# A change to a kernel

A Trainium2 kernel in raw Bass. Each change is traced through the code before it is run; then its result is given, and at the end why.

## The inputs

From the reference program:

~~~python
kernel_name = 'mk_adj_ffn_d2_adj_r2_eb9c73'
~~~

The reference program's inputs, by name, type and shape:

~~~text
x: float32 [4096, 128]
adj: float32 [4096, 4096]
L0_gnn_W: float32 [128, 128]
L0_gnn_b: float32 [128]
L0_ffn_W_in: float32 [128, 644]
L0_ffn_conv_w: float32 [384, 4]
L0_ffn_conv_b: float32 [384]
L0_ffn_dt_bias: float32 [4]
L0_ffn_A_log: float32 [4]
L0_ffn_D: float32 [4]
L0_ffn_norm_w: float32 [256]
L0_ffn_W_out: float32 [256, 128]
L0_ffn_W_lin: float32 [128, 128]
L0_ffn_b_lin: float32 [128]
L1_gnn_x2: float32 [4096, 128]
L1_gnn_eps1: float32 [1]
L1_gnn_eps2: float32 [1]
L1_gnn_W1: float32 [3, 128, 128]
L1_gnn_b1: float32 [3, 128]
L1_gnn_W2: float32 [3, 128, 128]
L1_gnn_b2: float32 [3, 128]
L1_gnn_Wm: float32 [128, 256]
L1_gnn_bm: float32 [128]
L1_ffn_Wr: float32 [128, 8]
L1_ffn_br: float32 [8]
L1_ffn_W1: float32 [8, 128, 128]
L1_ffn_b1: float32 [8, 128]
L1_ffn_g1: float32 [8, 128]
L1_ffn_be1: float32 [8, 128]
L1_ffn_m1: float32 [8, 128]
L1_ffn_v1: float32 [8, 128]
L1_ffn_W2: float32 [8, 128, 128]
L1_ffn_b2: float32 [8, 128]
L1_ffn_g2: float32 [8, 128]
L1_ffn_be2: float32 [8, 128]
L1_ffn_m2: float32 [8, 128]
L1_ffn_v2: float32 [8, 128]
L1_ffn_Wo: float32 [8, 128, 128]
L1_ffn_bo: float32 [8, 128]
~~~

## The kernel

This version passes the check below. Parts that the changes do not touch are left out, as marked.

~~~python
from contextlib import ExitStack
import concourse.bass as bass
from concourse import mybir
ALU = mybir.AluOpType
ACT = mybir.ActivationFunctionType
AX_X = mybir.AxisListType.X
F32 = mybir.dt.float32
F16 = mybir.dt.float16
BF16 = mybir.dt.bfloat16
T = 4096
D = 128
P = 128
NT = T // P
BT = 512
NB = T // BT
C = BT // P
GJ = 2
G = NT // GJ
SLOTS = 8
NBUF = 4
DI, DS, NH, HD = 256, 64, 4, 64
TAPS = 4
E = 8
LN_EPS, RMS_EPS, BN_EPS = 1e-5, 1e-5, 1e-3
KINDS = ["V" * 16, "VVVVHHVVHHHVVHHH", "H" * 16]
AHEAD = 4
EXPERT_FILL = (0, 1, 1, 0, 1, 0, 1, 1, 1, 0)
EARLY = G - 4
LEAD = 4
NBUF0, LEAD0 = 8, 6
SPLITS = [sum(k == "V" for k in kinds) for kinds in KINDS]
assert all(n % NBUF == 0 for n in SPLITS)
def saved0(i, hi=G):
    return sum(KINDS[1][q] == "H" for q in range(i, hi, NBUF0))
SAVED1 = SPLITS[1] // NBUF
_WIDTHS = [
# ... lines 37 to 51 left out
PARAMS = _at
def ts(i, n):
    return bass.ts(i, n)
def wait(eng, sem, value):
    if isinstance(value, int) and value <= 0:
        return
    eng.wait_ge(sem, value)
def build(nc, x_in, x2_in, adj_in, par_in, out):
    with ExitStack() as ctx:
        def sb(name, shape):
            return ctx.enter_context(nc.sbuf_tensor(name, shape, F32))
        def sbt(name, shape, dtype):
            return ctx.enter_context(nc.sbuf_tensor(name, shape, dtype))
        def bank(name):
            return ctx.enter_context(nc.psum_tensor(name, [P, BT], F32))
        def sem(name):
            return ctx.enter_context(nc.semaphore(name))
# ... lines 69 to 108 left out
        xbc = sb("xbc", [P, 3, TAPS - 1 + BT])
# ... lines 110 to 113 left out
        cs = wide[0:DS, 5]
        CH = C * NH
# ... lines 116 to 120 left out
        rest = sb("rest", [CH, P])
        mid = sbt("mid", [CH, P], BF16)
        rows = sbt("rows", [P, P], BF16)
# ... lines 124 to 129 left out
        dece = sb("dece", [P, 3, CH])
# ... lines 131 to 134 left out
        y = [sb(f"y{i}", [P, DI]) for i in range(2)]
        y2 = [sb(f"y2{i}", [P, DI]) for i in range(2)]
        y_t = [sb(f"y_t{i}", [P, DI]) for i in range(2)]
        ssq = sb("ssq", [P, C])
        msq = sb("msq", [P, C])
        rms = sb("rms", [P, C])
        state = sb("state", [DS, DI])
        lg = sb("lg", [P, 3, C, E])
        red = sb("red", [P, 3, C])
        gate = sb("gate", [P, C, E])
        gate_t = colsum[0:E, :]
        h1 = [wide[:, 3 + i] for i in range(2)]
        h2 = [wide[:, 5 + i] for i in range(2)]
        def pc(name, lo=0, hi=None, rows=P):
            a, b = COL[name]
            return par[0:rows, a + lo:(a + hi if hi is not None else b)]
        def as_halves(t):
            return t[:].bitcast(F16).rearrange("p t (k d) -> p t k d", k=2)
        sup16, feat16 = as_halves(sup), as_halves(feat)
        ring16 = ring[:].bitcast(F16).rearrange("p s j (k t) -> p s (j k) t", k=2).rearrange("p s (k j) t -> p s k j t", k=2)
        saved_halves = nc.dram_tensor("saved_halves", (NB, G, P, GJ, BT), F32, kind="Internal").ap()
# ... lines 156 to 161 left out
        b2, b3, b4, b5, b6, b7 = (bank(f"b{i}_ps") for i in range(2, 8))
# ... lines 163 to 180 left out
        consts_set = sem("consts_set")
# ... lines 182 to 192 left out
        p1 = {n: sem("p1_" + n) for n in names1}
# ... lines 194 to 197 left out
        def hold(engine):
            at = len(holds)
            holds.append(at)
            o = spare[:, at:at + 1]
            if engine is nc.gpsimd:
                engine.tensor_tensor(o, neg_half[:, 0:1], neg_half[:, 1:2], ALU.add)
            else:
                engine.tensor_copy(o, neg_half[:, 0:1])
        def x2_part(k, e):
            s = slice(2 * k, 2 * k + 2)
            split = feat16.rearrange("p (s e j) k d -> p s e j k d", e=2, j=GJ)[:, s, e]
            return x2_stage[:, e, :, s, :].rearrange("p j s d -> p s j d"), split[:, :, :, 0, :], split[:, :, :, 1, :]
        def counted(ph, b, q, kinds):
            before = sum(NB * sum(k in kinds for k in KINDS[i]) for i in range(ph))
            return before + b * sum(k in kinds for k in KINDS[ph]) + sum(k in kinds for k in KINDS[ph][:q + 1])
        def strip_loaded(ph, b, q):
            return 16 * ((ph * NB + b) * (G // SLOTS) + q // SLOTS + 1)
        def wait_strip_freed(eng, ph, b, q):
            if KINDS[ph][q] == "H":
                wait(eng, adj_used, counted(ph, b, q, "H"))
            else:
                wait(eng, lo_done, counted(ph, b, q, "V"))
        def wait_block_used(eng, ph, b):
            last = KINDS[ph][-1]
            wait(eng, split_used if last == "V" else adj_used, counted(ph, b, G - 1, last))
        def split_index(q):
            return KINDS[1][:q].count("V")
        def buffer(ph, q):
            if ph == 0:
                n = q % NBUF0
                return halves[:, n] if n < NBUF else halves0[:, n - NBUF]
            return halves[:, split_index(q) % NBUF]
        def whole(ap):
            return ap.rearrange("p k j t -> p (k j t)").bitcast(F32).rearrange("p (j t) -> p j t", j=GJ)
        def wait_saved(eng, ph, b, q):
            if ph == 0:
                i = q % NBUF0
                if saved0(i):
                    wait(eng, saved[i], 16 * (b * saved0(i) + saved0(i, q)))
            else:
                k = split_index(q)
                if isinstance(b, int) and b == 0 and k < NBUF and saved0(k):
                    wait(eng, saved[k], 16 * NB * saved0(k))
                wait(eng, saved_later[k % NBUF], 16 * (b * SAVED1 + k // NBUF))
        def make_hi(act, ph, b, lo, hi):
            for q in range(lo, hi):
                if KINDS[ph][q] == "H":
                    continue
                wait(act, adj_loaded[q % SLOTS], strip_loaded(ph, b, q))
                wait(act, split_used, counted(ph, b, q, "V") - (NBUF0 if ph == 0 else NBUF))
                wait_saved(act, ph, b, q)
                nc.scalar.activation(buffer(ph, q)[:, 0], ring[:, q % SLOTS], ACT.Copy).then_inc(hi_done, 1)
        def make_lo(dve, ph, b, lo, hi):
            for q in range(lo, hi):
                if KINDS[ph][q] == "H":
                    continue
                wait(dve, hi_done, counted(ph, b, q, "V"))
                dve.tensor_tensor(buffer(ph, q)[:, 1], ring[:, q % SLOTS], buffer(ph, q)[:, 0],
                                  ALU.subtract).then_inc(lo_done, 1)
        block = ctx.enter_context(nc.Block())
        @block.sync
        def _(sp):
            def free(ph, b, q):
                wait_strip_freed(sp, ph, b, q)
                if ph == 0 and KINDS[1][q] == "H":
                    sp.dma_start(saved_halves[b, q], whole(buffer(0, q))).then_inc(saved[q % NBUF0], 16)
                if ph == 1 and KINDS[1][q] == "V" and q >= AHEAD:
                    keep(b, q)
            def keep(b, q):
                wait_strip_freed(sp, 1, b, q)
                sp.dma_start(saved_halves[b, q], whole(buffer(1, q))).then_inc(saved_later[split_index(q) % NBUF], 16)
            def load(ph, b):
                first = isinstance(b, int) and b == 0
                for q in range(G):
# ... lines 272 to 277 left out
                    if KINDS[ph][q] == "V":
                        sp.dma_start(ring[:, q % SLOTS], adj_in[b, q]).then_inc(adj_loaded[q % SLOTS], 16)
                    else:
                        if ph == 1 and first:
                            wait(sp, saved[q % NBUF0], 16 * saved0(q % NBUF0, q + 1))
                        sp.dma_start(ring[:, q % SLOTS], saved_halves[b, q]).then_inc(adj_loaded[q % SLOTS], 16)
                    if ph == 1 and AHEAD <= q < 2 * AHEAD:
                        keep(b, q - AHEAD)
                    if ph == 0 and first and q == 0:
                        for j in range(GJ):
                            sp.dma_start(x2_stage[:, 1, j], x2_in[1, j]).then_inc(x2_loaded[1], 16)
            for j in range(GJ):
                sp.dma_start(x2_stage[:, 0, j], x2_in[0, j]).then_inc(x2_loaded[0], 16)
            for ph in range(3):
# ... lines 292 to 304 left out
        def _(pe):
            def mm(o, l, r, start=True, stop=True, **k):
                return nc.tensor.matmul(o, l, r, start=start, stop=stop, **k)
            def adjacency(ph, b, lo, hi, halved, free_sem):
                for q in range(lo, hi):
                    if q == 0:
# ... lines 311 to 324 left out
            def transposes(src, dst, n, done):
                for c in range(n):
                    ins = nc.tensor.transpose(dst[:, c * P:(c + 1) * P], src(c), ident)
                ins.then_inc(done, 1)
# ... lines 329 to 351 left out
            def degrees(a):
                wait(pe, p0["colsum"], a + 1)
                wait(pe, p0["deg"], a)
                for c in range(C):
                    ins = mm(b5[:, c:c + 1], colsum[:, c * P:(c + 1) * P], share[:])
                ins.then_inc(p0["deg_ps"], 1)
            def turn(b):
                wait(pe, ln_norm, 4 * (b + 1))
                wait(pe, p0["xt_sb"], b)
                transposes(lambda c: xhat[:, c, :], tr_ps, C, p0["xt_ps"])
            def support(b):
                wait(pe, p0["xt_sb"], b + 1)
                wait(pe, p0["sup"], b)
                for c in range(C):
                    ins = mm(b3[:, c * D:(c + 1) * D], xhat_t[:, c * P:(c + 1) * P], pc("g0_w"))
                ins.then_inc(p0["sup_ps"], 1)
            def mlp(a, l):
                if l == 0:
                    wait(pe, p0["z_sb"], a + 1)
                wait(pe, p0["h"], 3 * a + l)
                mm(b2[:], pc("mlp2_w", l * D, (l + 1) * D), z_t[:] if l == 0 else hid[l - 1][:]).then_inc(p0["mlp_ps"], 1)
            def merge(a):
                wait(pe, p0["h"], 3 * a + 3)
                wait(pe, p0["mg"], a)
                for c in range(C):
                    ins = mm(b4[:, c * D:(c + 1) * D], hid[2][:, c * P:(c + 1) * P], pc("wm", D, 2 * D))
                ins.then_inc(p0["mg_ps"], 1)
# ... lines 379 to 429 left out
            def chunk_scores(a, c):
                n = C * a + c
                wait(pe, p1["act"], 4 * a + 4)
                wait(pe, p1["xT"], n)
                if c == 0:
                    wait(pe, p1["tap"], 3 * a + 3)
                cc = slice(c * P, (c + 1) * P)
                for k in range(2):
                    nc.tensor.transpose(b4[:, k * P:(k + 1) * P], xs[k][:, cc], ident)
                nc.tensor.transpose(b4[:, DI:DI + DS], bs[:, cc], pc("ident", 0, DS, rows=DS)).then_inc(p1["xT_ps"], 1)
                wait(pe, p1["ee"], n)
                wait(pe, p1["dec"], a + 1)
                wait(pe, p1["dece"], 2 * a + 2)
                wait(pe, p1["rows"], 3 * a + 3)
                hc = slice(c * NH, (c + 1) * NH)
                mm(b5[:].rearrange("p (h l) -> p h l", h=NH), ident16[:], barred[:].unsqueeze(1).broadcast_to([P, NH, P]),
                   stop=False, skip_group_check=True)
                mm(b5[:].rearrange("p (h l) -> p h l", h=NH), rows[:], unpick[:, hc].unsqueeze(2).broadcast_to([P, NH, P]),
                   start=False, stop=False, skip_group_check=True)
                for h in range(NH):
                    ins = mm(b5[:, h * P:(h + 1) * P], pick[:, c * NH + h:c * NH + h + 1].broadcast_to([P, P]), rows[:],
                             start=False, stop=(h == NH - 1), skip_group_check=True)
                ins.then_inc(p1["rb_ps"], 1)
                wait(pe, p1["m"], n)
                mm(b2[:, 0:P], bs[:, cc], cs[:, cc]).then_inc(p1["gt_ps"], 1)
            def chunk_outputs(a, c):
                n = C * a + c
                i = c % 2
                cc = slice(c * P, (c + 1) * P)
                wait(pe, p1["xdd"], n + 1)
                wait(pe, p1["st"], n)
                mm(b3[0:DS, 0:DI], xt[i][:, DI:DI + DS], xdd[i][:]).then_inc(p1["st_ps"], 1)
                wait(pe, p1["y"], n)
                wait(pe, p1["zs"], 2 * a + 2)
                for k in range(2):
                    mm(b6[:, k * P:(k + 1) * P], xs[k][:, cc], skip_d[:, k, :], start=k == 0, stop=False,
                       skip_group_check=True)
                wait(pe, p1["m"], n + 1)
                wait(pe, p1["xdt"], n + 1)
                for h in range(NH):
                    mm(b6[:, h * HD:(h + 1) * HD], decay[i][:, h, :], xdt[i][:, h * HD:(h + 1) * HD],
                       start=False, stop=False, skip_group_check=True)
                mm(b6[:, DI:2 * DI], cs[:, cc], state[:], start=False, stop=True, skip_group_check=True).then_inc(p1["y_ps"], 1)
            def chunk_turn(a, c):
                n = C * a + c
                wait(pe, p1["y2"], n + 1)
                wait(pe, p1["yT"], n)
                for k in range(2):
                    ins = nc.tensor.transpose(b7[:, k * P:(k + 1) * P], y2[c % 2][:, k * P:(k + 1) * P], ident)
                ins.then_inc(p1["yT_ps"], 1)
            def chunk_project(a, c):
                n = C * a + c
                wait(pe, p1["yT"], n + 1)
                wait(pe, p1["x2"], n)
                for k in range(2):
                    ins = mm(tr_ps[:, 0:D], y_t[c % 2][:, k * P:(k + 1) * P], w_ol[:, k, :], start=(k == 0), stop=(k == 1))
                ins.then_inc(p1["o_ps"], 1)
            def iter1(b, here, before):
                a = b - 1
                seam = isinstance(b, int) and b == NB
                def fill(lo, hi):
                    if here:
                        adjacency(1, b, lo, hi, sup16, p1["z_sb"])
                    elif seam:
                        for q in range(lo, min(hi, EARLY)):
                            pe.wait_ge(p1["flo"], q // 2 + 1)
                            adjacency(2, 0, q, q + 1, feat16, None)
# ... lines 497 to 508 left out
                if before:
# ... lines 510 to 512 left out
                        ins = mm(b5[:, c * NH:(c + 1) * NH], xhat_t[:, c * P:(c + 1) * P],
                                 pc("w_in", 2 * DI + 2 * DS, 2 * DI + 2 * DS + NH))
                    ins.then_inc(p1["dtraw_ps"], 1)
                    wait(pe, p1["m"], C * a)
                    wait(pe, p1["st"], C * a)
                    wait(pe, p1["xT"], C * a)
                    for k, bk in enumerate((b2, b3, b4)):
                        mm(bk[:], pc("w_in", DI + k * P, DI + (k + 1) * P), xhat_t[:]).then_inc(p1["proj_ps"], 1)
                fill(6, 7)
                if before:
                    wait(pe, p1["y"], C * a)
                    wait(pe, p1["x1"], C * b)
                    for c in range(C):
# ... lines 526 to 530 left out
                if before:
                    wait(pe, p1["da"], b)
                    mm(b5[:, CH:2 * CH], tri[:], da[:]).then_inc(p1["cums_ps"], 1)
                fill(8, 9)
                if before:
                    wait(pe, p1["cols"], b)
                    acum = cols[:, 0, :, :].rearrange("p c h -> p (c h)")
                    mm(b5[:, 2 * CH:3 * CH], pc("last"), acum).then_inc(p1["end_ps"], 1)
                    nc.tensor.transpose(b5[0:CH, P:2 * P], acum, ident).then_inc(p1["rowT_ps"], 1)
                fill(9, 12)
                if before:
                    chunk_scores(a, 0)
                fill(12, 13)
                if before:
                    chunk_scores(a, 1)
                    chunk_outputs(a, 0)
                    chunk_scores(a, 2)
                    chunk_outputs(a, 1)
                    chunk_turn(a, 0)
                    chunk_scores(a, 3)
                    chunk_outputs(a, 2)
                    chunk_turn(a, 1)
                    chunk_project(a, 0)
# ... lines 554 to 571 left out
            def expert_in(a, e):
                n = E * a + e
                wait(pe, p2["h1"], n - 1 if e else n)
                bk = (b4, b5)[e % 2]
                if e == 0:
                    wait(pe, p2["xt_lo"], a + 1)
                mm(bk[:], ew1_16[:, e, 0], xt16[:, 0], start=True, stop=False)
                mm(bk[:], ew1_16[:, e, 1], xt16[:, 0], start=False, stop=False)
                mm(bk[:], ew1_16[:, e, 0], xt16[:, 1], start=False, stop=True).then_inc(p2["w1_ps"], 1)
            def expert_mid(a, e):
                n = E * a + e
                wait(pe, p2["h1"], n + 1)
                wait(pe, p2["h2"], n)
                mm(b6[:], pc("ew2", e * D, (e + 1) * D), h1[e % 2][:]).then_inc(p2["w2_ps"], 1)
            def expert_out(a, e):
                n = E * a + e
                wait(pe, p2["h2"], n + 1)
                wait(pe, p2["acc"], C * n)
                for c in range(C):
                    ins = mm(b7[:, c * D:(c + 1) * D], h2[e % 2][:, c * P:(c + 1) * P], pc("ewo", e * D, (e + 1) * D))
                ins.then_inc(p2["wo_ps"], 1)
# ... lines 593 to 595 left out
                def fill(n):
                    nonlocal at
                    if here:
                        adjacency(2, b, at, at + n, feat16, p2["z_sb"])
                        at += n
# ... lines 601 to 650 left out
        def _(act):
            A = nc.scalar.activation
            ew = COL["ew1"][0]
            act.dma_start(x[:, 0:C, :], x_in[:, 0:C, :]).then_inc(x_loaded, 16)
            def split_x2(k):
                for e in range(2):
                    act.wait_ge(x2_loaded[e], 32)
                    src, hi, _ = x2_part(k, e)
                    A(hi, src, ACT.Copy).then_inc(x2_hi, 1)
# ... lines 660 to 670 left out
            def mean(a):
                wait(act, p0["acc"], a + 1)
                wait(act, p0["mlp_ps"], 3 * a)
                A(z_t[:], acc_ps[:], ACT.Identity, scale=gain[:, 1:2]).then_inc(p0["z_sb"], 1)
            def turned(b):
                wait(act, p0["xt_ps"], b + 1)
                wait(act, p0["sup_ps"], b)
                A(xhat_t[:], tr_ps[:], ACT.Copy).then_inc(p0["xt_sb"], 1)
            def layer(a, l):
                wait(act, p0["mlp_ps"], 3 * a + l + 1)
                if l == 2:
                    wait(act, p0["mg_ps"], a)
                A(hid[l][:], b2[:], ACT.Relu, bias=pc("mlp2_b", l, l + 1)).then_inc(p0["h"], 1)
            def support(a):
                wait(act, p0["dis"], 5 * a + 5)
                wait(act, p0["sx"], 2 * a)
                wait(act, p0["slo"], a)
                for c in range(C):
                    A(fresh[:, c, :], sup[:, 4 * a + c, :], ACT.Copy, scale=dis[:, ts(4 * a + c, 1)]).then_inc(p0["s32"], 1)
                wait(act, p0["s32"], 4 * a + 4)
                A(sup16[:, ts(a, C), 0, :], fresh[:], ACT.Copy).then_inc(p0["shi"], 1)
# ... lines 692 to 698 left out
            def iter0(b):
                mean(b - 1)
                turned(b)
                make_hi(act, 0, b, LEAD0, 8)
                layer(b - 1, 0)
                make_hi(act, 0, b, 8, 12)
                layer(b - 1, 1)
                make_hi(act, 0, b, 12, 14)
                support(b - 1)
                make_hi(act, 0, b, 14, G)
                layer(b - 1, 2)
# ... lines 710 to 724 left out
            def next_halves(a):
                wait(act, l2_norm, 4 * a + 4)
                A(feat16[:, ts(a, C), 0, :], fresh[:], ACT.Copy).then_inc(p1["fhi"], 1)
            def iter1(b, here, upcoming):
                a = b - 1
                def hi(lo, hi):
                    make_hi(act, *here, lo, hi)
                wait_block_used(act, 1, a)
                wait(act, p1["zt_ps"], 4 * a)
                if isinstance(b, int) and b == 1:
                    wait(act, p0["mlp_ps"], 3 * NB)
                A(z_t[:], acc_ps[:], ACT.Copy).then_inc(p1["z_sb"], 1)
                hi(4, 8)
                wait(act, p1["xt_ps"], 4 * b)
                wait(act, p1["zp_ps"], 2 * a)
                if isinstance(b, int) and b == 1:
                    wait(act, p0["sup_ps"], NB)
                A(xhat_t[:], tr_ps[:], ACT.Copy).then_inc(p1["xt_sb"], 1)
                for k, bk in enumerate((b2, b3, b4)):
                    wait(act, p1["proj_ps"], 3 * a + k + 1)
                    wait(act, p1["carry"], a + 1)
                    A(xbc[:, k, TAPS - 1:], bk[:], ACT.Copy).then_inc(p1["xbc"], 1)
                    wait(act, p1["conv"], 9 * a)
                    w = pc("conv_w", k * TAPS + TAPS - 1, k * TAPS + TAPS)
                    A(conv[k][:, 0, :], bk[:], ACT.Identity, scale=w).then_inc(p1["tap"], 1)
                    if k == 0:
                        wait(act, p1["dta"], b)
                        A(dts[:, 2], dts[:, 1], ACT.Exp, scale=-1.0).then_inc(p1["dtexp"], 1)
                wait(act, p1["dtexp"], b)
                A(dts[:, 3], dts[:, 2], ACT.Ln, bias=1.0).then_inc(p1["dtln"], 1)
                hi(8, G)
                make_hi(act, *upcoming, 0, 1)
                for k, bk in enumerate((b6, b7)):
                    wait(act, p1["zp_ps"], 2 * a + k + 1)
                    wait(act, p1["y2"], C * a)
                    A(zs[:, 2 * k:2 * k + 2, :].rearrange("p c d -> p (c d)"), bk[:], ACT.Silu).then_inc(p1["zs"], 1)
                wait(act, p1["y_ps"], C * a)
                wait(act, p1["st_ps"], C * a)
                wait(act, p1["conv"], 9 * a + 7)
                cb = pc("conv_b", 2, 3)
                A(bs[:], conv[2][0:DS, 1, :], ACT.Silu, bias=cb[0:DS, :]).then_inc(p1["act"], 1)
                A(cs[:], conv[2][DS:2 * DS, 1, :], ACT.Silu, bias=cb[DS:2 * DS, :]).then_inc(p1["act"], 1)
                for k in range(2):
                    wait(act, p1["conv"], 9 * a + 8 + k)
                    A(xs[k][:], conv[k][:, 1, :], ACT.Silu, bias=pc("conv_b", k, k + 1)).then_inc(p1["act"], 1)
                wait(act, p1["mid"], b)
                A(rows[32:32 + CH, :], mid[:], ACT.Copy).then_inc(p1["rows"], 1)
                wait(act, p1["end_ps"], b)
                A(dece[:, 1:3].rearrange("p k n -> p (k n)"), b5[:, CH:3 * CH], ACT.Exp).then_inc(p1["dece"], 1)
                wait(act, p1["dec"], b)
                A(dece[:, 0], dec[:], ACT.Exp).then_inc(p1["dece"], 1)
                A(xbc[:, :, 0:TAPS - 1], xbc[:, :, BT:BT + TAPS - 1], ACT.Copy).then_inc(p1["carry"], 1)
                for step in range(C + 2):
                    if step < C:
                        c, n, i = step, C * a + step, step % 2
                        wait(act, p1["xT_ps"], n + 1)
                        wait(act, p1["st_ps"], n - 1)
                        A(xt[i][:], b4[:, 0:DI + DS], ACT.Copy).then_inc(p1["xT"], 1)
                        wait(act, p1["rb_ps"], n + 1)
                        wait(act, p1["y_ps"], n - 1)
                        A(decay[i][:].rearrange("p h l -> p (h l)"), b5[:], ACT.Exp).then_inc(p1["ee"], 1)
                    if step >= 2:
                        c, n, i = step - 2, C * a + step - 2, step % 2
                        wait(act, p1["y2"], n + 1)
                        wait(act, p1["ssq"], n)
                        wait(act, p1["o_ps"], n - 1)
                        A(y_t[i][:], y2[i][:], ACT.Square, accum_out=ssq[:, c:c + 1]).then_inc(p1["ssq"], 1)
                        wait(act, p1["yT_ps"], n + 1)
                        wait(act, p1["ssq"], n + 1)
                        A(y_t[i][:], b7[:, 0:DI], ACT.Copy).then_inc(p1["yT"], 1)
                    if 1 <= step < AHEAD:
                        make_hi(act, *upcoming, step, step + 1)
                    if step == 1 and (not isinstance(b, int) or b > 1):
                        next_halves(a - 1)
            act.wait_ge(p1["carry"], 1)
            iter1(1, (1, 1), (1, 2))
            with act.Fori(2, NB - 1) as b:
# ... lines 802 to 805 left out
            def iter2(b):
# ... lines 807 to 810 left out
                for l in range(3):
                    wait(act, p2["mlp_ps"], 3 * a + l + 1)
                    if l == 2:
                        wait(act, p2["mg_ps"], a)
                    A(hid[l][:], b2[:], ACT.Relu, bias=pc("mlp1_b", l, l + 1)).then_inc(p2["h"], 1)
                wait(act, p2["xt_ps"], b)
                wait(act, p2["w1_ps"], E * a)
                A(xhat_t[:], tr_ps[:], ACT.Copy).then_inc(p2["xt_sb"], 1)
                A(xt16[:, 0], tr_ps[:], ACT.Copy).then_inc(p2["xt_hi"], 1)
                wait(act, p2["sub"], b)
                A(lg[:, 2], lg[:, 1], ACT.Exp).then_inc(p2["ex"], 1)
                for e in range(E + 1):
                    if e < E:
                        n = E * a + e
                        wait(act, p2["w1_ps"], n + 1)
                        wait(act, p2["w2_ps"], n - 1)
                        A(h1[e % 2][:], (b4, b5)[e % 2][:], ACT.Relu, scale=bn_s[:, e:e + 1], bias=bn_f[:, e:e + 1]).then_inc(p2["h1"], 1)
                    if e >= 1:
                        n = E * a + e - 1
# ... lines 830 to 837 left out
        def _(dve):
            V = nc.vector
            def norm_stats(n, tile):
# ... lines 841 to 850 left out
                wait(dve, ln_rstd, n)
                V.tensor_scalar(var[:], mv[:, :, 1], LN_EPS, None, ALU.add).then_inc(ln_var, 1)
            def norm_apply(n, tile, dst):
                wait(dve, ln_rstd, n + 1)
                for c in range(C):
                    V.tensor_scalar(dst(c), tile(c), mv[:, c, 0:1], rstd[:, c:c + 1], ALU.subtract, ALU.mult).then_inc(ln_norm, 1)
            def next_sums(a, lo, hi):
                wait(dve, p1["x2"], C * a + hi)
                hold(V)
                for c in range(lo, hi):
                    V.bn_stats(stats2[:, c, :], x[:, C * a + c, :]).then_inc(l2_stats, 1)
            def next_aggregate(a):
                wait(dve, l2_stats, 4 * a + 4)
                hold(V)
                for c in range(C):
                    V.bn_aggr(mv2[:, c, :], stats2[:, c, :]).then_inc(l2_aggr, 1)
                wait(dve, l2_aggr, 4 * a + 4)
                V.tensor_scalar(var2[:], mv2[:, :, 1], LN_EPS, None, ALU.add).then_inc(l2_var, 1)
            def next_apply1(a):
                wait(dve, l2_rstd, a + 1)
                for c in range(C):
                    V.tensor_scalar(fresh[:, c, :], x[:, C * a + c, :], mv2[:, c, 0:1], rstd2[:, c:c + 1],
                                    ALU.subtract, ALU.mult).then_inc(l2_norm, 1)
            V.memset(neg_half[:], -0.5).then_inc(consts_set, 1)
            V.memset(state[:], 0.0).then_inc(consts_set, 1)
            V.memset(ones16[:], 1.0).then_inc(consts_set, 1)
            V.memset(share[:], 1.0 / 32).then_inc(consts_set, 1)
            dve.wait_ge(consts_set, 4)
            def split_x2(k):
                for e in range(2):
                    dve.wait_ge(x2_hi, 2 * k + e + 1)
                    src, hi, lo = x2_part(k, e)
                    V.tensor_tensor(lo, src, hi, ALU.subtract).then_inc(x2_lo, 1)
            split_x2(0)
            make_lo(dve, 0, 0, 0, 2)
# ... lines 886 to 889 left out
            def prepare_gain():
                dve.wait_ge(par_loaded, 16)
                V.tensor_scalar(gain[:, 0:1], pc("eps1"), 1.0, 1.0, ALU.add, ALU.add).then_inc(prep_dve, 1)
                V.tensor_scalar(gain[:, 1:2], pc("eps2"), 1.0, 1.0, ALU.add, ALU.add).then_inc(prep_dve, 1)
            def prepare():
                dve.wait_ge(prep_act, 1)
                V.tensor_scalar(a_neg[:, 1:2], a_neg[:, 0:1], -1.0, None, ALU.mult).then_inc(prep_dve, 1)
                dve.wait_ge(prep_dve, 3)
                for k in range(2):
                    V.tensor_scalar(skip_d[:, k, :], ident, pc("skip", k, k + 1), None, ALU.mult).then_inc(prep_dve, 1)
                dve.wait_ge(prep_pe, 1)
                for k in range(2):
                    V.tensor_scalar(w_ol[:, k, :], b6[:, k * P:(k + 1) * P], pc("norm_w", k, k + 1), None, ALU.mult).then_inc(prep_dve, 1)
                for k, at in enumerate((pc("dt_bias", rows=NH), a_neg[:, 1:2])):
                    V.tensor_scalar(head_in[:, k], pc("ident", 0, NH, rows=NH).unsqueeze(1).broadcast_to([NH, C, NH]), at, None,
                                    ALU.mult).then_inc(prep_dve, 1)
                V.memset(rows[:], 0.0).then_inc(rows_set, 1)
                V.memset(pick[:], 0.0).then_inc(rows_set, 1)
                V.memset(unpick[:], 0.0).then_inc(rows_set, 1)
# ... lines 909 to 917 left out
            def rows4(ap):
                return ap[:].rearrange("p (c d) -> p c d", c=C)
            def bias4(name):
                return pc(name).unsqueeze(1).broadcast_to([P, C, D])
            def row_sums(a):
                wait_block_used(dve, 0, a)
                wait(dve, p0["deg_ps"], a)
                V.tensor_copy(colsum[:], b7[:]).then_inc(p0["colsum"], 1)
            def degree(a):
                wait(dve, p0["deg_ps"], a + 1)
                wait(dve, p0["dis"], 5 * a)
                V.tensor_scalar(deg[:], b5[:, 0:C], 1.0, None, ALU.add).then_inc(p0["deg"], 1)
            def support(b):
                wait(dve, p0["sup_ps"], b + 1)
                V.tensor_tensor(sup[:, ts(b, C), :], rows4(b3), bias4("g0_b"), ALU.add).then_inc(p0["sup"], 1)
            def merged(a):
                wait(dve, p0["mg_ps"], a + 1)
                V.tensor_tensor(side[:, ts(a, C), :], rows4(b4), bias4("bm"), ALU.add).then_inc(p0["mg"], 1)
            def support_lo(a):
                wait(dve, p0["shi"], a + 1)
                t = ts(a, C)
                V.tensor_tensor(sup16[:, t, 1, :], fresh[:], sup16[:, t, 0, :], ALU.subtract).then_inc(p0["slo"], 1)
            def next_stats(b):
                norm_stats(b, lambda c: x[:, 4 * b + c, :])
            def next_apply(b):
                wait(dve, p0["xt_ps"], b)
                norm_apply(b, lambda c: x[:, 4 * b + c, :], lambda c: xhat[:, c, :])
# ... lines 945 to 998 left out
            make_lo(dve, 1, 1, 0, AHEAD)
            V.memset(xbc[:, :, 0:TAPS - 1], 0.0).then_inc(p1["carry"], 1)
            def next_halves(a):
                wait(dve, l2_norm, 4 * a + 4)
                wait(dve, p1["fhi"], a + 1)
                V.tensor_tensor(feat16[:, ts(a, C), 1, :], fresh[:], feat16[:, ts(a, C), 0, :], ALU.subtract).then_inc(p1["flo"], 1)
            def iter1(b, here, upcoming):
                a = b - 1
                t0 = 4 * a
                def lo(q0, q1):
                    make_lo(dve, *here, q0, q1)
# ... lines 1010 to 1013 left out
                for c in range(C):
                    wait(dve, p1["zt_ps"], 4 * a + 4)
                    V.scalar_tensor_tensor(out=x[:, t0 + c, :], in0=b7[:, c * P:(c + 1) * P], scalar=dis[:, ts(t0 + c, 1)],
                                           in1=x[:, t0 + c, :], op0=ALU.mult, op1=ALU.add).then_inc(p1["x1"], 1)
                wait(dve, p1["x1"], 4 * a + 4)
                n = NB + a
# ... lines 1020 to 1023 left out
                wait(dve, p1["dtraw_ps"], b)
                V.tensor_tensor(dts[:, 0], b5[:, 0:CH], head[:, 0], ALU.add).then_inc(p1["dtv"], 1)
                wait(dve, p1["dtv"], b)
                V.scalar_tensor_tensor(out=dts[:, 1], in0=dts[:, 0], scalar=-1.0, in1=dts[:, 0], op0=ALU.mult, op1=ALU.max).then_inc(p1["dta"], 1)
                if late:
                    next_sums(a - 1, C - 1, C)
                    next_aggregate(a - 1)
                def taps(j, i):
                    for m, k in enumerate((2, 0, 1)):
                        if i == 0:
                            wait(dve, p1["xbc"], 3 * a + k + 1)
                            wait(dve, p1["tap"], 3 * a + k + 1)
                            wait(dve, p1["act"], 4 * a)
                        else:
                            wait(dve, p1["conv"], 9 * a + 3 * (i - 1) + m + 1)
                        V.scalar_tensor_tensor(out=conv[k][:, (i + 1) % 2, :], in0=xbc[:, k, j:j + BT],
                                               scalar=pc("conv_w", k * TAPS + j, k * TAPS + j + 1), in1=conv[k][:, i % 2, :],
                                               op0=ALU.mult, op1=ALU.add).then_inc(p1["conv"], 1)
                taps(2, 0)
                dt = cols[:, 1].rearrange("p c h -> p (c h)")
                wait(dve, p1["dtln"], b)
                wait(dve, p1["xdt"], C * a)
                V.scalar_tensor_tensor(out=dt, in0=dts[:, 0], scalar=0.0, in1=dts[:, 3], op0=ALU.max, op1=ALU.add).then_inc(p1["dt"], 1)
                wait(dve, p1["dt"], b)
                V.tensor_tensor(da[:], dt, head[:, 1], ALU.mult).then_inc(p1["da"], 1)
                taps(1, 1)
                ac = cols[:, 0].rearrange("p c h -> p (c h)")
                wait(dve, p1["cums_ps"], b)
                V.tensor_copy(ac, b5[:, CH:2 * CH]).then_inc(p1["cols"], 1)
                taps(0, 2)
                wait(dve, p1["rowT_ps"], b)
                wait(dve, p1["rb_ps"], C * a)
                V.tensor_copy(rows[0:CH, :], b5[0:CH, P:2 * P]).then_inc(p1["rows"], 1)
                wait(dve, p1["end_ps"], b)
                wait(dve, p1["cols"], b)
                V.tensor_tensor(dec[:], b5[:, 2 * CH:3 * CH], ac, ALU.subtract).then_inc(p1["dec"], 1)
                wait(dve, p1["rows"], 3 * a + 1)
                V.tensor_tensor(rest[:], b5[0:CH, P:2 * P], rows[0:CH, :], ALU.subtract).then_inc(p1["rest"], 1)
                wait(dve, p1["rest"], b)
                V.tensor_copy(mid[:], rest[:]).then_inc(p1["mid"], 1)
                wait(dve, p1["mid"], b)
                V.tensor_tensor(rows[64:64 + CH, :], rest[:], mid[:], ALU.subtract).then_inc(p1["rows"], 1)
                lo(8, G)
                if late:
                    next_apply1(a - 1)
                make_lo(dve, *upcoming, 0, 1)
                def heads(ap, n):
                    return ap.unsqueeze(2).broadcast_to([ap.shape[0], NH, n])
                for step in range(C + 3):
                    if step < C:
                        c, n, i = step, C * a + step, step % 2
                        wait(dve, p1["ee"], n + 1)
                        wait(dve, p1["gt_ps"], n + 1)
                        V.tensor_tensor(decay[i][:], decay[i][:], b2[:, 0:P].unsqueeze(1).broadcast_to([P, NH, P]), ALU.mult).then_inc(p1["m"], 1)
                    if 1 <= step <= C:
                        c, n, i = step - 1, C * a + step - 1, (step - 1) % 2
                        wait(dve, p1["y_ps"], n + 1)
                        wait(dve, p1["dece"], 2 * a + 2)
                        wait(dve, p1["y2"], n - 1)
                        V.tensor_tensor(y[i][:].rearrange("p (h d) -> p h d", h=NH), b6[:, DI:2 * DI].rearrange("p (h d) -> p h d", h=NH),
                                        heads(dece[:, 1, c * NH:(c + 1) * NH], HD), ALU.mult).then_inc(p1["y0"], 1)
                        wait(dve, p1["st"], n)
                        st = state[:].rearrange("p (h d) -> p h d", h=NH)
                        V.tensor_tensor(st, st, heads(dece[0:DS, 2, c * NH:(c + 1) * NH], HD), ALU.mult).then_inc(p1["stmul"], 1)
                        wait(dve, p1["y0"], n + 1)
                        V.tensor_tensor(y[i][:], b6[:, 0:DI], y[i][:], ALU.add).then_inc(p1["y"], 1)
                        wait(dve, p1["stmul"], n + 1)
                        wait(dve, p1["st_ps"], n + 1)
                        V.tensor_tensor(state[:], state[:], b3[0:DS, 0:DI], ALU.add).then_inc(p1["st"], 1)
                    if step >= 3:
                        c, n = step - 3, C * a + step - 3
                        wait(dve, p1["o_ps"], n + 1)
                        wait(dve, p1["rms"], n + 1)
                        wait(dve, p1["x1b"], a + 1)
                        V.scalar_tensor_tensor(out=x[:, t0 + c, :], in0=tr_ps[:, 0:D], scalar=rms[:, c:c + 1], in1=x[:, t0 + c, :],
                                               op0=ALU.mult, op1=ALU.add).then_inc(p1["x2"], 1)
                    if 1 <= step < AHEAD:
                        make_lo(dve, *upcoming, step, step + 1)
                    if step == C and late:
                        next_halves(a - 1)
                    if step == C + 1:
                        next_sums(a, 0, C - 1)
            for i in range(NBUF, NBUF0):
# ... lines 1107 to 1116 left out
            def iter2(b):
# ... lines 1118 to 1121 left out
                wait(dve, p2["xm"], b)
                V.tensor_tensor(xb, rows4(b3), xb, ALU.add).then_inc(p2["x3"], 1)
                wait(dve, p2["x3"], b)
                n = 2 * NB + a
# ... lines 1126 to 1166 left out
        def _(pool):
            Q = nc.gpsimd
            def norm_rstd(n):
                wait(pool, ln_var, n + 1)
                Q.tensor_tensor(rstd[:], var[:], neg_half[:, 0:C], ALU.pow).then_inc(ln_rstd, 1)
            def next_rstd(a):
                wait(pool, l2_var, a + 1)
                Q.tensor_tensor(rstd2[:], var2[:], neg_half[:, 0:C], ALU.pow).then_inc(l2_rstd, 1)
# ... lines 1175 to 1193 left out
            def degrees(a):
                wait(pool, p0["deg"], a + 1)
                d = p0["dis"]
                hold(Q)
                Q.tensor_scalar(dg[:, 0, :], deg[:], 0.0, None, ALU.is_equal).then_inc(d, 1)
                wait(pool, d, 5 * a + 1)
                Q.tensor_tensor(dg[:, 1, :], deg[:], dg[:, 0, :], ALU.add).then_inc(d, 1)
                Q.tensor_scalar(dg[:, 3, :], dg[:, 0, :], -1.0, 1.0, ALU.mult, ALU.add).then_inc(d, 1)
                wait(pool, d, 5 * a + 3)
                Q.tensor_tensor(dg[:, 2, :], dg[:, 1, :], neg_half[:, 0:C], ALU.pow).then_inc(d, 1)
                wait(pool, d, 5 * a + 4)
                Q.tensor_tensor(dis[:, ts(a, C)], dg[:, 2, :], dg[:, 3, :], ALU.mult).then_inc(d, 1)
            def own_share(a):
                tb = ts(a, C)
                wait(pool, p0["s32"], 4 * a + 4)
                wait(pool, p0["sx"], 2 * a)
                hold(Q)
                Q.tensor_tensor(decay[1][:], fresh[:], dis[:, tb].unsqueeze(2).broadcast_to([P, C, D]), ALU.mult).then_inc(p0["sx"], 1)
                wait(pool, p0["sx"], 2 * a + 1)
                hold(Q)
                Q.tensor_tensor(x[:, tb, :], x[:, tb, :], decay[1][:], ALU.add).then_inc(p0["sx"], 1)
            norm_rstd(1)
            batch_norm()
            def iter0(b):
                degrees(b - 1)
                norm_rstd(b + 1)
                own_share(b - 1)
# ... lines 1221 to 1272 left out
            def iter2(b):
                a = b - 1
                tb = ts(a, C)
                hold(Q)
                Q.tensor_tensor(x[:, tb, :], x[:, tb, :], side[:, tb, :], ALU.add).then_inc(p2["xm"], 1)
                norm_rstd(2 * NB + a)
                wait(pool, p2["acc"], C * E * (a + 1))
                pool.dma_start(out[a], x[:, tb, :]).then_inc(out_stored, 16)
# ... lines 1281 to 1286 left out
def kernel(**inputs):
# ... lines 1288 to 1293 left out
    def put(name, a, rows=P):
        lo, hi = COL[name]
        par[0:rows, lo:hi] = a
# ... lines 1297 to 1336 left out
    args = [nc.dram_tensor(n, a.shape, mybir.dt.from_np(a.dtype), kind="ExternalInput").ap() for n, a in arrays.items()]
    res = nc.dram_tensor("out_dram", (NB, P, C, D), F32, kind="ExternalOutput").ap()
# ... lines 1339 to 1342 left out
~~~

## The check

Each version is built for the chip and then run in the instruction-level simulator with its race detector on. The run must end, and the outputs must be finite and agree with the reference within bounds. A version can fail by a data race, a semaphore race, a deadlock, NaN or inf, wrong values, a read of memory that it has not written, or a refusal by the build. The simulator fills memory that was never written with NaN and refuses most reads of bytes that still belong to an earlier tile. The race detector takes semaphore waits and drains, with what follows from them, as order. Queue order serves between TensorE's matmuls and transposes, except in the row-tile case below; on another engine it does not order a compute instruction's write after an earlier compute instruction's read, whatever the distance. It also counts as data races, when nothing orders them, two engines on one PSUM bank and 32-partition quadrant, reads included; two matmuls from different row tiles of one tiling mode into one bank and quadrant; and two Pool instructions in which different Q7 cores both read or both write the same 16 partitions, the cores being counted from each operand's start partition. A wait on an engine's compute instruction covers its earlier compute instructions. Most reads of SBUF or PSUM bytes last written under another tensor's name are refused, padding included.

## Change 1, to the kernel above

~~~diff
--- before.py
+++ after.py
@@ -24,6 +24,7 @@
 LN_EPS, RMS_EPS, BN_EPS = 1e-5, 1e-5, 1e-3
 KINDS = ["V" * 16, "VVVVHHVVHHHVVHHH", "H" * 16]
 AHEAD = 4
+KEEP = (4, 5, 8, 9)
 EXPERT_FILL = (0, 1, 1, 0, 1, 0, 1, 1, 1, 0)
 EARLY = G - 4
 LEAD = 4
@@ -138,7 +139,7 @@
         ssq = sb("ssq", [P, C])
         msq = sb("msq", [P, C])
         rms = sb("rms", [P, C])
-        state = sb("state", [DS, DI])
+        state = [sb(f"state{i}", [DS, DI]) for i in range(2)]
         lg = sb("lg", [P, 3, C, E])
         red = sb("red", [P, 3, C])
         gate = sb("gate", [P, C, E])
@@ -281,8 +282,8 @@
                         if ph == 1 and first:
                             wait(sp, saved[q % NBUF0], 16 * saved0(q % NBUF0, q + 1))
                         sp.dma_start(ring[:, q % SLOTS], saved_halves[b, q]).then_inc(adj_loaded[q % SLOTS], 16)
-                    if ph == 1 and AHEAD <= q < 2 * AHEAD:
-                        keep(b, q - AHEAD)
+                    if ph == 1 and q in KEEP:
+                        keep(b, KEEP.index(q))
                     if ph == 0 and first and q == 0:
                         for j in range(GJ):
                             sp.dma_start(x2_stage[:, 1, j], x2_in[1, j]).then_inc(x2_loaded[1], 16)
@@ -469,7 +470,7 @@
                 for h in range(NH):
                     mm(b6[:, h * HD:(h + 1) * HD], decay[i][:, h, :], xdt[i][:, h * HD:(h + 1) * HD],
                        start=False, stop=False, skip_group_check=True)
-                mm(b6[:, DI:2 * DI], cs[:, cc], state[:], start=False, stop=True, skip_group_check=True).then_inc(p1["y_ps"], 1)
+                mm(b6[:, DI:2 * DI], cs[:, cc], state[i][:], start=False, stop=True, skip_group_check=True).then_inc(p1["y_ps"], 1)
             def chunk_turn(a, c):
                 n = C * a + c
                 wait(pe, p1["y2"], n + 1)
@@ -516,7 +517,7 @@
                     wait(pe, p1["m"], C * a)
                     wait(pe, p1["st"], C * a)
                     wait(pe, p1["xT"], C * a)
-                    for k, bk in enumerate((b2, b3, b4)):
+                    for k, bk in ((2, b4), (0, b2), (1, b3)):
                         mm(bk[:], pc("w_in", DI + k * P, DI + (k + 1) * P), xhat_t[:]).then_inc(p1["proj_ps"], 1)
                 fill(6, 7)
                 if before:
@@ -537,13 +538,15 @@
                     acum = cols[:, 0, :, :].rearrange("p c h -> p (c h)")
                     mm(b5[:, 2 * CH:3 * CH], pc("last"), acum).then_inc(p1["end_ps"], 1)
                     nc.tensor.transpose(b5[0:CH, P:2 * P], acum, ident).then_inc(p1["rowT_ps"], 1)
-                fill(9, 12)
+                fill(9, 11)
                 if before:
                     chunk_scores(a, 0)
-                fill(12, 13)
+                fill(11, 12)
                 if before:
                     chunk_scores(a, 1)
                     chunk_outputs(a, 0)
+                fill(12, 13)
+                if before:
                     chunk_scores(a, 2)
                     chunk_outputs(a, 1)
                     chunk_turn(a, 0)
@@ -740,20 +743,18 @@
                 if isinstance(b, int) and b == 1:
                     wait(act, p0["sup_ps"], NB)
                 A(xhat_t[:], tr_ps[:], ACT.Copy).then_inc(p1["xt_sb"], 1)
-                for k, bk in enumerate((b2, b3, b4)):
-                    wait(act, p1["proj_ps"], 3 * a + k + 1)
+                for m, (k, bk) in enumerate(((2, b4), (0, b2), (1, b3))):
+                    wait(act, p1["proj_ps"], 3 * a + m + 1)
                     wait(act, p1["carry"], a + 1)
                     A(xbc[:, k, TAPS - 1:], bk[:], ACT.Copy).then_inc(p1["xbc"], 1)
                     wait(act, p1["conv"], 9 * a)
                     w = pc("conv_w", k * TAPS + TAPS - 1, k * TAPS + TAPS)
                     A(conv[k][:, 0, :], bk[:], ACT.Identity, scale=w).then_inc(p1["tap"], 1)
-                    if k == 0:
+                    if m == 0:
                         wait(act, p1["dta"], b)
                         A(dts[:, 2], dts[:, 1], ACT.Exp, scale=-1.0).then_inc(p1["dtexp"], 1)
                 wait(act, p1["dtexp"], b)
                 A(dts[:, 3], dts[:, 2], ACT.Ln, bias=1.0).then_inc(p1["dtln"], 1)
-                hi(8, G)
-                make_hi(act, *upcoming, 0, 1)
                 for k, bk in enumerate((b6, b7)):
                     wait(act, p1["zp_ps"], 2 * a + k + 1)
                     wait(act, p1["y2"], C * a)
@@ -767,12 +768,11 @@
                 for k in range(2):
                     wait(act, p1["conv"], 9 * a + 8 + k)
                     A(xs[k][:], conv[k][:, 1, :], ACT.Silu, bias=pc("conv_b", k, k + 1)).then_inc(p1["act"], 1)
-                wait(act, p1["mid"], b)
-                A(rows[32:32 + CH, :], mid[:], ACT.Copy).then_inc(p1["rows"], 1)
-                wait(act, p1["end_ps"], b)
+                wait(act, p1["rowT_ps"], b)
                 A(dece[:, 1:3].rearrange("p k n -> p (k n)"), b5[:, CH:3 * CH], ACT.Exp).then_inc(p1["dece"], 1)
                 wait(act, p1["dec"], b)
                 A(dece[:, 0], dec[:], ACT.Exp).then_inc(p1["dece"], 1)
+                hi(8, G)
                 A(xbc[:, :, 0:TAPS - 1], xbc[:, :, BT:BT + TAPS - 1], ACT.Copy).then_inc(p1["carry"], 1)
                 for step in range(C + 2):
                     if step < C:
@@ -792,7 +792,7 @@
                         wait(act, p1["yT_ps"], n + 1)
                         wait(act, p1["ssq"], n + 1)
                         A(y_t[i][:], b7[:, 0:DI], ACT.Copy).then_inc(p1["yT"], 1)
-                    if 1 <= step < AHEAD:
+                    if step < AHEAD:
                         make_hi(act, *upcoming, step, step + 1)
                     if step == 1 and (not isinstance(b, int) or b > 1):
                         next_halves(a - 1)
@@ -872,7 +872,7 @@
                     V.tensor_scalar(fresh[:, c, :], x[:, C * a + c, :], mv2[:, c, 0:1], rstd2[:, c:c + 1],
                                     ALU.subtract, ALU.mult).then_inc(l2_norm, 1)
             V.memset(neg_half[:], -0.5).then_inc(consts_set, 1)
-            V.memset(state[:], 0.0).then_inc(consts_set, 1)
+            V.memset(state[0][:], 0.0).then_inc(consts_set, 1)
             V.memset(ones16[:], 1.0).then_inc(consts_set, 1)
             V.memset(share[:], 1.0 / 32).then_inc(consts_set, 1)
             dve.wait_ge(consts_set, 4)
@@ -1031,8 +1031,7 @@
                 def taps(j, i):
                     for m, k in enumerate((2, 0, 1)):
                         if i == 0:
-                            wait(dve, p1["xbc"], 3 * a + k + 1)
-                            wait(dve, p1["tap"], 3 * a + k + 1)
+                            wait(dve, p1["tap"], 3 * a + m + 1)
                             wait(dve, p1["act"], 4 * a)
                         else:
                             wait(dve, p1["conv"], 9 * a + 3 * (i - 1) + m + 1)
@@ -1061,12 +1060,12 @@
                 V.tensor_tensor(rest[:], b5[0:CH, P:2 * P], rows[0:CH, :], ALU.subtract).then_inc(p1["rest"], 1)
                 wait(dve, p1["rest"], b)
                 V.tensor_copy(mid[:], rest[:]).then_inc(p1["mid"], 1)
+                V.tensor_copy(rows[32:32 + CH, :], rest[:]).then_inc(p1["rows"], 1)
                 wait(dve, p1["mid"], b)
                 V.tensor_tensor(rows[64:64 + CH, :], rest[:], mid[:], ALU.subtract).then_inc(p1["rows"], 1)
                 lo(8, G)
                 if late:
                     next_apply1(a - 1)
-                make_lo(dve, *upcoming, 0, 1)
                 def heads(ap, n):
                     return ap.unsqueeze(2).broadcast_to([ap.shape[0], NH, n])
                 for step in range(C + 3):
@@ -1077,19 +1076,21 @@
                         V.tensor_tensor(decay[i][:], decay[i][:], b2[:, 0:P].unsqueeze(1).broadcast_to([P, NH, P]), ALU.mult).then_inc(p1["m"], 1)
                     if 1 <= step <= C:
                         c, n, i = step - 1, C * a + step - 1, (step - 1) % 2
+                        wait(dve, p1["dece"], 2 * a + 2)
+                        wait(dve, p1["st"], n)
+                        wait(dve, p1["y_ps"], n)
+                        V.tensor_tensor(state[1 - i][:].rearrange("p (h d) -> p h d", h=NH),
+                                        state[i][:].rearrange("p (h d) -> p h d", h=NH),
+                                        heads(dece[0:DS, 2, c * NH:(c + 1) * NH], HD), ALU.mult).then_inc(p1["stmul"], 1)
+                        wait(dve, p1["stmul"], n + 1)
+                        wait(dve, p1["st_ps"], n + 1)
+                        V.tensor_tensor(state[1 - i][:], state[1 - i][:], b3[0:DS, 0:DI], ALU.add).then_inc(p1["st"], 1)
                         wait(dve, p1["y_ps"], n + 1)
-                        wait(dve, p1["dece"], 2 * a + 2)
                         wait(dve, p1["y2"], n - 1)
                         V.tensor_tensor(y[i][:].rearrange("p (h d) -> p h d", h=NH), b6[:, DI:2 * DI].rearrange("p (h d) -> p h d", h=NH),
                                         heads(dece[:, 1, c * NH:(c + 1) * NH], HD), ALU.mult).then_inc(p1["y0"], 1)
-                        wait(dve, p1["st"], n)
-                        st = state[:].rearrange("p (h d) -> p h d", h=NH)
-                        V.tensor_tensor(st, st, heads(dece[0:DS, 2, c * NH:(c + 1) * NH], HD), ALU.mult).then_inc(p1["stmul"], 1)
                         wait(dve, p1["y0"], n + 1)
                         V.tensor_tensor(y[i][:], b6[:, 0:DI], y[i][:], ALU.add).then_inc(p1["y"], 1)
-                        wait(dve, p1["stmul"], n + 1)
-                        wait(dve, p1["st_ps"], n + 1)
-                        V.tensor_tensor(state[:], state[:], b3[0:DS, 0:DI], ALU.add).then_inc(p1["st"], 1)
                     if step >= 3:
                         c, n = step - 3, C * a + step - 3
                         wait(dve, p1["o_ps"], n + 1)
@@ -1097,7 +1098,7 @@
                         wait(dve, p1["x1b"], a + 1)
                         V.scalar_tensor_tensor(out=x[:, t0 + c, :], in0=tr_ps[:, 0:D], scalar=rms[:, c:c + 1], in1=x[:, t0 + c, :],
                                                op0=ALU.mult, op1=ALU.add).then_inc(p1["x2"], 1)
-                    if 1 <= step < AHEAD:
+                    if step < AHEAD:
                         make_lo(dve, *upcoming, step, step + 1)
                     if step == C and late:
                         next_halves(a - 1)
~~~

### Trace

**Step 1, the hunks.**
- `KEEP = (4, 5, 8, 9)`: SP now issues keep(0..3) after the loads of strips 4, 5, 8, 9. Touches `halves`, `saved_halves`, `saved_later`.
- `state` becomes two [DS, DI] tensors. Touches the PE y matmul, the memset, and the DVE recurrence on b3 and b6.
- Projection order becomes (2,b4), (0,b2), (1,b3) on PE and ACT; the Exp for `dtexp` moves to m == 0.
- PE fills are re-cut: 9..11, 11..12, then 12..13 after `chunk_outputs(a, 0)`.
- ACT: `hi(8, G)` moves behind the `dece` Exps; upcoming strip 0 moves into step 0.
- ACT: the `mid` wait and the `rows[32:48]` write are removed; the first `dece` Exp now waits on `rowT_ps`.

**Step 2, KEEP.** V strips of phase 1 are 0,1,2,3,6,7,11,12, with split indices 0..7. Buffer 0 is rewritten at q=6, which waits for saved_later[0] >= 16*(2b+1); keep(0) is issued at q=4. Buffer 1 at q=7 needs keep(1), issued at q=5. Buffers 2 and 3 are rewritten at q=11 and 12, and their keeps are issued at q=8 and 9. Could SP fail to reach q=8? Slot 0 needs only strip 0's `lo_done`. The later keeps of 11 and 12 use the same semaphores after these. The index stays in 0..3. Some `load` lines are left out; the printed waits close this.

**Step 3, state buffers.** For n = 4a+c, i = c%2, DVE reads state[i] and writes state[1-i]. At c=0 it goes 0 to 1, at c=3 it goes 1 to 0, and the next block starts at state[0], the memset one. state[1] is written by the stmul line before PE reads it at c=1, since DVE's chunk 0 update precedes it. Which line orders that read? `wait(pe, p1["st"], n)` in `chunk_outputs`, before the y matmul in the same queue. Does overwriting state[1-i] collide with PE's read for n-1? `wait(dve, p1["y_ps"], n)` covers it. DVE's own earlier read of that buffer is covered by `wait(dve, p1["st"], n)`. The in-place add waits for `stmul` n+1 and `st_ps` n+1. PE issues `st_ps` before waiting on y, so no cycle arises.

**Step 4, projections and taps.** PE's m-th increment is now k = 2, 0, 1; ACT waits for 3a+m+1 in that same order, and the DVE loop uses (2,0,1) as well. Dropping the `xbc` wait leaves `tap` 3a+m+1, the increment of an ACT instruction issued after the xbc copy; under the check a wait on a compute instruction covers earlier compute instructions of that engine. The order holds. The Exp at m == 0 still waits for `dta` b, which needs only `dtraw_ps`.

**Step 5, moved split work.** ACT now reaches `hi(8, G)` after `dece`, which needs `dec`. `dec` needs `end_ps`, issued after fill(8,9), and DVE does it before `lo(8, G)`. Strips 8, 9 and 10 are H, so fill(9,11) needs no new split. fill(11,12) needs strip 11; DVE makes its lo before step 0, while ACT makes its hi before step 0, and neither waits for chunk work there. For the upcoming block, strip 2 waits for split 6 (q=11) used, placed by PE before scores 1. Strip 3 in step 3 waits for split 7 (q=12), placed before scores 2. `chunk_outputs(a, 0)` before that fill needs `xdd`, `m` and `y`, whose printed producers do not depend on strip 12's use. No cycle shows.

**Step 6, rows.** `V.tensor_copy(rows[32:32 + CH, :], rest[:])` has CH = 16, one fp32 SBUF source and a bf16 SBUF destination at partition 32. It rounds as `mid` does. `rest` is complete by `wait(dve, p1["rest"], b)`. Previous PE reads of `rows` end before `wait(dve, p1["rb_ps"], C * a)`. The count is still three per block, and `rows` >= 3a+1 can now be met only by the first. Values stay right.

**Step 7, what the removed `mid` wait ordered.** The ACT line is now:
`wait(act, p1["rowT_ps"], b)` then `A(dece[:, 1:3]..., b5[:, CH:3 * CH], ACT.Exp)`.
It reads b5 columns 16..47 on all 128 partitions. PE is finished with b5 at that point, because rowT is its last write there before scores, and scores wait for `dece`.

Does DVE touch b5 at that time? After the same `rowT_ps` wait, DVE runs:
- `V.tensor_copy(rows[0:CH, :], b5[0:CH, P:2 * P])`, quadrant 0;
- `V.tensor_tensor(dec[:], b5[:, 2 * CH:3 * CH], ac, ALU.subtract)`, all quadrants;
- `V.tensor_tensor(rest[:], b5[0:CH, P:2 * P], ...)`, quadrant 0.

Before the change, `mid` b stood after `rest` on DVE, so all three reads had finished before ACT's Exp.

**Step 8, another order?** Take b=1, a=0. ACT's latest DVE wait before the Exp is `conv` 9a+9 = 9, from the last tap of `taps(0, 2)`. That tap precedes all three b5 reads, so it orders only the cums copy. `wait(act, p1["dec"], b)` comes after the first Exp, not before. In the other direction, DVE's waits between `taps(0, 2)` and `rest` are `rowT_ps`, `rb_ps`, `end_ps`, `cols` and `rows`, none from ACT's Exp; `dece` is waited on only in the step loop. For a middle block, b=4, `rb_ps` >= 12 is the previous block's, and the picture is the same. So nothing orders ACT's read of b5 against DVE's reads in the same bank and quadrants. The Trainium skill's page "PSUM — Partial Sum Buffer" states that a ScalarE read with a VectorE read in one bank and quadrant raises the collision, even on disjoint columns. The check counts reads too.

**Step 9, remaining places.** The carry copy reads xbc after the `conv` 9 wait, so the taps have finished. b6's y reads still follow `y_ps` n+1, and b3's add follows `st_ps` n+1. No further conflict shows.

**Step 10, weighing.** The state, KEEP and fill changes close on their waits. The `dece` Exp on b5 is unordered against DVE's `rows`, `dec` and `rest` reads in every block, starting with the first. No deadlock or wrong value precedes it in the printed lines. The forecast is a PSUM bank conflict on b5, reported as a data race.

Verdict before the run: it fails with a data race (chance of passing: 5 in 100).

### Result

The version failed with a data race.

~~~text
PsumBankConflict: PSUM bank conflict (core 0): Activation READ(b5_ps) and the earlier DVE READ(b5_ps) both use PSUM bank 5, partitions 0-31, and nothing orders them: the earlier instruction is DVE instruction #374 and engine Activation is only synchronized with DVE instructions through #372.
Prior Instruction I-4897 : DVE TensorTensor wait:S[p1_cols]>=1 out=[dt.float32@dec_set:[[16, 128], [1, 16]]] in=[dt.float32@b5_ps_set+32:[[512, 128], [1, 16]], dt.float32@cols_set:[[32, 128], [1, 16]]] op=AluOpType.subtract  update:S[p1_dec]++1
Current Instruction I-3672 : ACT Activation wait:S[p1_rowT_ps]>=1 out=[dt.float32@dece_set+16:[[48, 128], [1, 32]]] in=[dt.float32@b5_ps_set+16:[[512, 128], [1, 32]], 0, 1, 0] func=ActivationFunctionType.Exp  update:S[p1_dece]++1
Prior Instruction Traceback:
  File 
~~~

## Trying a fix

Steps 7 and 8 found it: Activation's Exp, I-3672, has DVE order only through #372, while I-4897, #374, is the `dec` read of `b5`. Waiting for `dec` alone would leave the later `rest` read unordered, so here the wait is made to count `rest`.

~~~diff
--- before.py
+++ after.py
@@ -769,5 +769,5 @@
                     wait(act, p1["conv"], 9 * a + 8 + k)
                     A(xs[k][:], conv[k][:, 1, :], ACT.Silu, bias=pc("conv_b", k, k + 1)).then_inc(p1["act"], 1)
-                wait(act, p1["rowT_ps"], b)
+                wait(act, p1["rest"], b)
                 A(dece[:, 1:3].rearrange("p k n -> p (k n)"), b5[:, CH:3 * CH], ACT.Exp).then_inc(p1["dece"], 1)
                 wait(act, p1["dec"], b)
~~~

The `rest` increment covers the `rows`, `dec` and `rest` reads of `b5`, and DVE's own wait for `rowT_ps` carries PE's order to ACT. DVE reaches `rest` without needing `dece` or `hi(8, G)`, so no cycle appears, and no count changes. The remaining risk is a second fault in the moved split work or the state buffers, whose printed waits close; left-out lines keep some doubt. Chance of passing: 85 in 100.

The patched version passed the check.

The run confirms that the wait on `rest` orders every conflicting `b5` read and hides no second fault in the check; it was not run on a chip. The patch cures the fault. It gives up the overlap of ACT's first `dece` Exp with those DVE reads, which the change had opened, and leaves the `dec` wait implied. Order the other way, with DVE waiting for that Exp before its `rows` copy, was untested.

## Why change 1 failed

The rule is in the check and in the Trainium skill's page "PSUM — Partial Sum Buffer": ScalarE and VectorE reads of one bank and quadrant collide, with error 1004 and mostly wrong data when they overlap in time. Before the change, the `mid` wait kept them apart, because `mid` is written after `rest`, DVE's last `b5` read in that stretch. On a chip the outputs could be wrong; it was not run on one.

The trace in hindsight. The forecast was right, and steps 7 and 8 decided it: they hold. One word in step 8 is too strong: the last tap does not order "only the cums copy", since the earlier add into `dts[:, 0]` also reads `b5` and comes before that tap; the verdict does not depend on it. Step 5 names three of the six semaphores that `chunk_outputs` waits for, leaving out `st`, `zs` and `xdt`, and leans on "whose printed producers", but the producers of `xdd` and `xdt` are not printed, so that closure was partly a guess. The patched version keeps the state pair, `KEEP`, the fills and the `rows` copy, and its pass settles those doubts for the check, though no run tested each alone.

To carry over. When a wait is removed or swapped, list every access by another engine to the same PSUM bank and quadrant, reads included, that the old wait covered, and check that something still orders each. The wait need not name a PSUM reader: `mid` is copied from SBUF and covered the `b5` reads only because they came earlier on DVE.
